# A change to a kernel

A Trainium2 kernel in raw Bass. Each change is traced through the code before it is run; then its result is given, and at the end why.

## The inputs

The reference program's inputs, by name, type and shape:

~~~text
x: float32 [8, 112, 256]
ctx_1024: float32 [8, 375, 256]
mask_Bx1xSxS2_ik1: int32 [8, 1, 112, 375]
L0_attn_Wa_w: float32 [256, 256]
L0_attn_Wa_b: float32 [256]
L0_attn_Wb_w: float32 [256, 256]
L0_attn_Wb_b: float32 [256]
L0_attn_Wo_w: float32 [256, 256]
L0_attn_Wo_b: float32 [256]
L0_attn_C_w: float32 [256, 256]
L0_attn_C_b: float32 [256]
L0_attn_ln_g: float32 [256]
L0_attn_ln_b: float32 [256]
L0_attn_f1_w: float32 [1024, 256]
L0_attn_f1_b: float32 [1024]
L0_attn_f2_w: float32 [256, 1024]
L0_attn_f2_b: float32 [256]
L0_attn_p_w: float32 [256, 256]
L0_attn_p_b: float32 [256]
L0_attn_head_weights: float32 [16]
L0_xattn_Wq: float32 [256, 256]
L0_xattn_bq: float32 [256]
L0_xattn_Wk: float32 [256, 256]
L0_xattn_bk: float32 [256]
L0_xattn_Wv: float32 [256, 256]
L0_xattn_bv: float32 [256]
L0_ffn_w_router: float32 [256, 8]
L0_ffn_w_gating: float32 [256, 8]
L0_ffn_w_gate: float32 [8, 256, 1024]
L0_ffn_w_up: float32 [8, 256, 1024]
L0_ffn_w_down: float32 [8, 1024, 256]
~~~

## The kernel

This version passes the check below. Parts that the changes do not touch are left out, as marked.

~~~python
import concourse.bass as bass
from concourse import mybir
from contextlib import ExitStack
F32 = mybir.dt.float32
F32R = mybir.dt.float32r
I32 = mybir.dt.int32
ALU = mybir.AluOpType
ACT = mybir.ActivationFunctionType
AX = mybir.AxisListType
B, S, D = 8, 112, 256
SK = 375
H, DH = 16, 16
P = 128
KB = D // P
T = B * S
HALF = T // 2
BH = B // 2
FF = 1024
NF = FF // P
E = 8
KT, NK = 125, 3
HH = H // KB
HG = 4
NG = H // HG
GP = HG * DH
MR = S + HH
VW = DH + 1
RING = 4
LEAD = RING - 1
LN_EPS = 1e-5
MASKED = -1e30
W_A, W_B, W_O, W_C, W_P, W_Q, W_K, W_V = range(8)
C_A, C_B, C_Q, C_K, C_F1, C_F2 = 0, 2, 4, 6, 8, 16
R_C, R_O, R_HEAD, R_G, R_B, R_P, R_V = range(7)
GATE_SCALE = 10.0 / (1.0 + 1.4901161193847656e-08)
TB = ((0, 1), (6, 7), (4, 5), (2, 3), (6, 7), (6,), (6,), (0, 1), (7, 1))
ZB, FB, PB = (0, 2), (4, 2), (4, 2)
QB = ((4, 5), (6, 6))
BESIDE = (2 * B * D + 4 * KB * T + BH * D + D + 6 * HALF + NF * D
# ... lines 40 to 44 left out
LAG = 2
def decoder_layer(nc, x, context, mask, square, ff1, ff2, columns, rows, router, gate, up, down, constants, out):
    ctx = ExitStack()
    with ctx:
        def sb(name, shape, dt=F32, to=ctx):
            return to.enter_context(nc.sbuf_tensor(name, shape, dt))
        def sem(name):
            return ctx.enter_context(nc.semaphore(name))
# ... lines 53 to 76 left out
        cw_dram = nc.dram_tensor("cw_dram", (E, T), F32, kind="Internal").ap()
        bank = ctx.enter_context(nc.psum_tensor("bank", [P, 8, 512], F32))
# ... lines 79 to 84 left out
        hT = sb("hT", [P, KB, T], to=one)
        uT = aT
        uhi, ulo = qhi, qlo
        zb = sb("zb", [S, BH, D], to=one)
        bsum = sb("bsum", [S, D], to=one)
        fT = sb("fT", [P, 2, HALF], to=one)
        fhi = sb("fhi", [P, 2, HALF], F32R, to=one)
        flo = sb("flo", [P, 2, HALF], F32R, to=one)
        w2lo = sb("w2lo", [P, 2, NF // 2 * D], F32R, to=one)
        one.close()
# ... lines 95 to 109 left out
        x1n, qf = (xn, x3), (bT, x3T)
        x1T = (nT[:, :, 0:HALF], x3T[:, :, 0:HALF])
        sb("beside", [P, BESIDE], to=two)
        for part in ("high", "low"):
# ... lines 114 to 116 left out
        qboth = sb("qboth", [P, 2, NG, S], to=two)
        vs = sb("vs", [KT, 2, NK, H, VW], to=two)
        mask_in = sb("mask_in", [S, 2, SK], I32, to=two)
        some = sb("some", [S, 2, 1], to=two)
        two.close()
        three = ctx.enter_context(ExitStack())
        x3hi, x3lo = qhi, qlo
        cwb = sb("cwb", [P, E, T], to=three)
        sg = sb("sg", [P, 2, T], to=three)
        hid = sb("hid", [P, T], to=three)
        hhi = sb("hhi", [P, 2, T], F32R, to=three)
        lg = sb("lg", [S, B, 2, E], to=three)
        lmax = sb("lmax", [S, B, 2], to=three)
        lsum = sb("lsum", [S, B, 2], to=three)
        cw = sb("cw", [S, B, E], to=three)
        cws = sb("cws", [S, B], to=three)
        cwT = sb("cwT", [E, T], to=three)
        sb("under_x3", [P, UNDER_X3], to=three)
        hlo = sb("hlo", [P, 2, T], F32R, to=three)
        yw = sb("yw", [P, KB, T], to=three)
        acc = sb("acc", [P, KB, T], to=three)
        three.close()
        in_x = [sem(f"in_x{n}") for n in range(2)]
        in_consts, in_rows, in_ab, in_oc, in_pq, in_kv, in_router = map(
            sem, ("in_consts", "in_rows", "in_ab", "in_oc", "in_pq", "in_kv", "in_router"))
        in_ff = [sem(f"in_ff{n}") for n in range(2)]
        in_ctx = [sem(f"in_ctx{n}") for n in range(2)]
        in_mask = [sem(f"in_mask{n}") for n in range(2)]
        in_w = [sem(f"in_w{n}") for n in range(2)]
        out_cw, in_cw, out_done = sem("out_cw"), sem("in_cw"), sem("out_done")
        var_ready, rstd_ready, norm_ready = sem("var_ready"), sem("rstd_ready"), sem("norm_ready")
        dve_step = sem("dve_step")
        pool_step = sem("pool_step")
        turned, turned_out = sem("turned"), sem("turned_out")
        ab_done, a_ready, b_ready, h_ready = sem("ab_done"), sem("a_ready"), sem("b_ready"), sem("h_ready")
        z_done, z_ready, zb_ready, u_ready = sem("z_done"), sem("z_ready"), sem("zb_ready"), sem("u_ready")
        ffw_hi, ffw_lo, u_split = sem("ffw_hi"), sem("ffw_lo"), sem("u_split")
        fhi_ready = sem("fhi_ready")
        f1_done, gelu_ready, f_split, f2_done, v_ready = (
            sem("f1_done"), sem("gelu_ready"), sem("f_split"), sem("f2_done"), sem("v_ready"))
        p_done, x1_ready, q_done, q_float, q_ready = (
            sem("p_done"), sem("x1_ready"), sem("q_done"), sem("q_float"), sem("q_ready"))
        kv_done, khi_ready, kv_out, mb_ready, mb_some = (
            sem("kv_done"), sem("khi_ready"), sem("kv_out"), sem("mb_ready"), sem("mb_some"))
        qboth_ready, qb_ready, s_done, max_ready = (
            sem("qboth_ready"), sem("qb_ready"), sem("s_done"), sem("max_ready"))
        maxT_done, maxT_out, weighed_ready = sem("maxT_done"), sem("maxT_out"), sem("weighed_ready")
        st_done, exp_done, pv_done, o_out, o_step = (
            sem("st_done"), sem("exp_done"), sem("pv_done"), sem("o_out"), sem("o_step"))
        att_consts = sem("att_consts")
        passed = sem("passed")
        x3_float, x3_split, lg_done, soft_exp, lg_ready, cw_ready, cwT_done, cwT_ready = map(
            sem, ("x3_float", "x3_split", "lg_done", "soft_exp", "lg_ready", "cw_ready", "cwT_done", "cwT_ready"))
        w_hi, w_lo, g_done, u_done, silu_ready, h_float, hhi_ready, h_split = map(
            sem, ("w_hi", "w_lo", "g_done", "u_done", "silu_ready", "h_float", "hhi_ready", "h_split"))
        chunk_used, y_out, acc_done, fin_done, fin_out = map(
            sem, ("chunk_used", "y_out", "acc_done", "fin_done", "fin_out"))
        last_done, last_out, last_added0, last_added1 = map(
            sem, ("last_done", "last_out", "last_added0", "last_added1"))
        START = ((st_done, 4), (kv_out, 1), (max_ready, 2), (exp_done, 2), (pv_done, 2), (o_out, 1),
                 (maxT_done, 1), (maxT_out, 2), (weighed_ready, 4), (chunk_used, RING), (silu_ready, 1), (h_float, 2), (h_split, 1),
                 (y_out, 1), (acc_done, 3))
        def started(s):
            return sum(n for other, n in START if other is s)
        def at(eng, s, count):
            eng.wait_ge(s, count + started(s))
        def at_all(eng, *counts):
            for s, n in counts:
                at(eng, s, n)
                eng.sem_inc(passed, 1)
        def begin(eng, *sems):
            for s in sems:
                eng.sem_inc(s, started(s))
        def half(b):
            return slice(b * HALF, (b + 1) * HALF)
        def seq(b):
            return slice(b * S, (b + 1) * S)
        def pair(n):
            return bank[:, n:n + 2, 0:HALF]
# ... lines 196 to 198 left out
        def raw_part(slot, what):
            if what < 2:
                return raw[:, slot, what * 4 * D:(what + 1) * 4 * D].rearrange("p (k f) -> p k f", k=KB)
            return raw[:, slot, 8 * D:12 * D].rearrange("p (n d) -> p n d", n=4)
        def raw_chunk(slot, n, what):
            if what < 2:
                return raw_part(slot, what)[:, :, n * P:(n + 1) * P]
            return raw_part(slot, 2)[:, n, :]
        def chunk(w, r, what):
            part = w[:, r, what * 2 * P:(what + 1) * 2 * P]
            return part.rearrange("p (k f) -> p k f", k=KB) if what < 2 else part
        block = ctx.enter_context(nc.Block())
        @block.sync
# ... lines 212 to 224 left out
            def load_experts(e, s):
                f = slice(s * FF // 2, (s + 1) * FF // 2)
                n = slice(s * NF // 2, (s + 1) * NF // 2)
                sp.dma_start(raw_part(s, 0), gate_v[e, :, :, f]).then_inc(in_w[s], 16)
                sp.dma_start(raw_part(s, 1), up_v[e, :, :, f]).then_inc(in_w[s], 16)
                sp.dma_start(raw_part(s, 2), down_v[e, :, n, :]).then_inc(in_w[s], 16)
            def load_batch(b, s):
                sp.dma_start(cxt[:, s, :, :], context[b]).then_inc(in_ctx[s], 16)
                sp.dma_start(mask_in[:, s, :], mask[b]).then_inc(in_mask[s], 16)
# ... lines 234 to 260 left out
        def _(pool):
            count = [0]
            def link(ins):
                count[0] += 1
                ins.then_inc(pool_step, 1)
                pool.wait_ge(pool_step, count[0])
            begin(pool, weighed_ready, acc_done)
            link(pool.memset(nhalf[:, :], -0.5))
            def rsqrt(ln, part, bs=None):
                pool.wait_ge(var_ready, 2 * ln + part + 1)
                bs = bs or slice(part * BH, (part + 1) * BH)
                pool.tensor_tensor(rstd[:, ln, bs], var[:, ln, bs], nhalf[:, bs], ALU.pow).then_inc(rstd_ready, 1)
            rsqrt(0, 0)
            rsqrt(0, 1)
            def weight_low(n, c):
                hi, lo = ((w1hi, w1lo), (w2hi, w2lo))[n]
                pool.wait_ge(ffw_hi, 2 * n + c + 1)
                pool.tensor_tensor(lo[:, c, :], raw[:, n, c * FF:(c + 1) * FF], hi[:, c, :].bitcast(F32),
                                   ALU.subtract).then_inc(ffw_lo, 1)
            def add_ln_b(h):
                pool.wait_ge(z_ready, h + 1)
                if h:
                    pool.wait_ge(u_ready, h)
                pool.tensor_tensor(zb[:, :, :], zt[:, h * BH:(h + 1) * BH, :],
                                   rowv[0:S, R_B, :].unsqueeze(1).to_broadcast([S, BH, D]), ALU.add)\
                    .then_inc(zb_ready, 1)
            def hidden_low(f):
                pool.wait_ge(fhi_ready, f + 1)
                pool.tensor_tensor(flo[:, f % 2, :], fT[:, f % 2, :], fhi[:, f % 2, :].bitcast(F32),
                                   ALU.subtract).then_inc(f_split, 1)
            weight_low(0, 0)
            weight_low(0, 1)
            weight_low(1, 0)
            add_ln_b(0)
            rsqrt(1, 0)
            weight_low(1, 1)
            add_ln_b(1)
            rsqrt(1, 1)
            for f in range(2 * NF):
                hidden_low(f)
                if f == NF + 2:
                    rsqrt(2, 0)
            def spread(b, s, k):
                pool.wait_ge(qboth_ready, b + 1)
                for part, dst in enumerate(qb[s]):
                    for g in (2 * k, 2 * k + 1):
                        q = qboth[:, part, g, :].unsqueeze(1).to_broadcast([P, HG, S])
                        m = headmask.unsqueeze(2).to_broadcast([P, HG, S])
                        pool.tensor_tensor(dst[:, g, :, :], q, m, ALU.mult).then_inc(qb_ready, 1)
            def weigh_rows(b, k, first=False):
                at(pool, maxT_out, 2 * b + k + 1)
                if not first:
                    at(pool, st_done, 6 * (b - 1) + 3 * (k + 1))
                for i in range(2):
                    heads = slice(i * HG, (i + 1) * HG)
                    v = smaxT[:, k, :].unsqueeze(1).to_broadcast([MR, HG, S])
                    m = rowmask[0:MR, heads].unsqueeze(2).to_broadcast([MR, HG, S])
                    pool.tensor_tensor(weighed[:, k, heads, :], v, m, ALU.mult).then_inc(weighed_ready, 1)
            spread(0, 0, 0)
            spread(0, 0, 1)
            weigh_rows(0, 0, True)
            rsqrt(2, 1)
            def attend(b, s):
                at(pool, st_done, 6 * (b - 1) + 3)
                spread(b + 1, 1 - s, 0)
                weigh_rows(b, 1)
                at(pool, st_done, 6 * b)
                spread(b + 1, 1 - s, 1)
                weigh_rows(b + 1, 0)
            def split_low(e, n):
                at(pool, w_hi, 8 * e + n + 1)
                for what in range(3):
                    ins = pool.tensor_tensor(chunk(wlo, n % RING, what), raw_chunk(n // 4, n % 4, what),
                                             chunk(whi, n % RING, what).bitcast(F32), ALU.subtract)
                ins.then_inc(w_lo, 1)
            with pool.Fori(0, 3) as i:
# ... lines 337 to 345 left out
            def accumulate(e):
                for m in range(KB):
                    at(pool, y_out, KB * e + m + 1)
                    at(pool, acc_done, KB * e + m)
                    pool.tensor_tensor(acc[:, m, :], acc[:, m, :], yw[:, m, :], ALU.add).then_inc(acc_done, 1)
# ... lines 351 to 356 left out
            def expert(e, more):
                for n in range(LEAD, NF):
                    split_low(e, n)
                    if n == LEAD:
                        accumulate(e - 1)
                if more:
                    for n in range(LEAD):
                        split_low(e + 1, n)
# ... lines 365 to 368 left out
            for h in range(2):
                pool.wait_ge(last_out, 2 * h + 1)
                pool.tensor_tensor(acc[:, 0, half(h)], acc[:, 0, half(h)], yw[:, 0, half(h)], ALU.add)\
                    .then_inc(last_added0, 1)
        @block.scalar
        def _(act):
            begin(act, exp_done, maxT_out, silu_ready)
            def turn_out(n, dst):
                act.wait_ge(turned, n + 1)
                if len(TB[n]) == 1:
                    ins = act.activation(dst, bank[:, TB[n][0], 0:HALF], ACT.Copy)
                elif TB[n][1] == TB[n][0] + 1:
                    ins = act.activation(dst, pair(TB[n][0]), ACT.Copy)
                else:
                    for k in range(KB):
                        ins = act.activation(dst[:, k, :], bank[:, TB[n][k], 0:HALF], ACT.Copy)
                ins.then_inc(turned_out, 1)
            turn_out(0, nT[:, :, half(0)])
            act.wait_ge(in_consts, 32)
            for h in range(2):
                if h:
                    turn_out(1, nT[:, :, half(1)])
                for m in range(KB):
                    act.wait_ge(ab_done, 4 * h + m + 1)
                    act.activation(aT[:, m, half(h)], bank[:, 2 + m, 0:HALF], ACT.Tanh,
                                   bias=cols[:, C_A + m:C_A + m + 1]).then_inc(a_ready, 1)
            for n, hi in enumerate((w1hi, w2hi)):
                act.wait_ge(in_ff[n], 16)
                for c in range(2):
                    act.activation(hi[:, c, :], raw[:, n, c * FF:(c + 1) * FF], ACT.Copy).then_inc(ffw_hi, 1)
            def key_high(b, s, k, kbank=7):
                act.wait_ge(kv_done, 5 * b + k + 1)
                for i in range(2):
                    own = slice(i * GP, (i + 1) * GP)
                    ins = act.activation(keys[own, s, 2 * k + i, 0:SK], bank[own, kbank, 0:SK], ACT.Identity,
                                         bias=cols[own, C_K + k:C_K + k + 1])
                ins.then_inc(khi_ready, 1)
            key_high(0, 0, 0)
            act.wait_ge(h_ready, 4)
            turn_out(2, uT[:, :, half(0)])
            key_high(0, 0, 1, 6)
            def hidden_high(f):
                n = f % NF
                act.wait_ge(f1_done, f + 1)
                if f >= 2:
                    act.wait_ge(f_split, f - 1)
                act.activation(fT[:, f % 2, :], bank[:, f % 2, 0:HALF], ACT.Gelu,
                               bias=cols[:, C_F1 + n:C_F1 + n + 1]).then_inc(gelu_ready, 1)
                act.wait_ge(gelu_ready, f + 1)
                if f >= 2:
                    act.wait_ge(f2_done, f - 1)
                act.activation(fhi[:, f % 2, :], fT[:, f % 2, :], ACT.Copy).then_inc(fhi_ready, 1)
            for f in range(2 * NF):
                hidden_high(f)
                if f == 5:
                    turn_out(3, uT[:, :, half(1)])
                if f == NF + 5:
                    turn_out(4, x1T[0])
            def both(b):
                act.wait_ge(qb_ready, 8 * b)
                first_both(b)
            def first_both(b):
                for rows in (slice(0, GP), slice(GP, P)):
                    for i in range(2):
                        own = slice(i * GP, (i + 1) * GP)
                        ins = act.activation(qboth[rows, :, i:NG:2, :],
                                             qhl[own, :, :, bass.ds(b * S, S)].bitcast(F32), ACT.Copy)
                ins.then_inc(qboth_ready, 1)
            def max_out(b, k):
                at(act, maxT_done, 2 * b + k + 1)
                at(act, weighed_ready, 2 * (2 * b + k) - 2)
                act.activation(smaxT[:, k, :], bank[0:MR, 7, 0:S], ACT.Copy)\
                   .then_inc(maxT_out, 1)
            def exps(b, u):
                k, t = u // NK, u % NK
                at(act, st_done, 6 * b + u + 1)
                at(act, pv_done, 2 * b + k - 1)
                act.activation(prob[:, k, t, :].rearrange("p (g t) -> p g t", g=2),
                               bank[0:KT, 2 + 2 * (u % 2):4 + 2 * (u % 2), 0:HG * S], ACT.Exp).then_inc(exp_done, 1)
            act.wait_ge(q_ready, 1)
            first_both(0)
            max_out(0, 0)
            def split_high(e, n):
                c = 8 * e + n
                if n % 4 == 0:
                    act.wait_ge(in_w[n // 4], 48 * (e + 1))
                at(act, chunk_used, c + 1 - RING)
                for what in range(3):
                    ins = act.activation(chunk(whi, n % RING, what), raw_chunk(n // 4, n % 4, what), ACT.Copy)
                ins.then_inc(w_hi, 1)
            def attend(b, s, more, first=False):
                if more:
                    key_high(b + 1, 1 - s, 0)
                exps(b, 0)
                if more:
                    both(b + 1)
                exps(b, 1)
                if first:
                    turn_out(5, x1T[1][:, 0, :])
                    turn_out(6, x1T[1][:, 1, :])
                if not more:
                    split_high(0, 0)
                max_out(b, 1)
                exps(b, 2)
                if more:
                    key_high(b + 1, 1 - s, 1)
                exps(b, 3)
                if not more:
                    split_high(0, 1)
                    turn_out(7, x3T[:, :, half(0)])
                exps(b, 4)
                if more:
                    max_out(b + 1, 0)
                else:
                    split_high(0, 2)
                exps(b, 5)
            attend(0, 0, True, True)
            act.wait_ge(q_ready, 2)
            with act.Fori(0, 3) as i:
                for s in (1, 0):
                    attend(2 * i + 2 - s, s, True)
            attend(7, 1, False)
            turn_out(8, x3T[:, :, half(1)])
            def silu(e, n):
                f = 8 * e + n
                act.wait_ge(g_done, f + 1)
                at(act, h_float, f - 1)
                act.activation(sg[:, n % 2, :].rearrange("p (h t) -> p h t", h=2), pair(0), ACT.Silu)\
                   .then_inc(silu_ready, 1)
# ... lines 498 to 501 left out
            def weights_out():
                act.wait_ge(cwT_done, 1)
                act.activation(cwT[:, :].rearrange("e (h t) -> e h t", h=2), bank[0:E, 6:8, 0:HALF], ACT.Copy)\
               .then_inc(cwT_ready, 1)
            def expert(e, more, first=False):
                for n in range(NF):
                    if not (first and n == 0):
                        silu(e, n)
                    if first and n == 1:
                        weights_out()
                    if n < NF - LEAD:
                        split_high(e, n + LEAD)
                    elif more:
                        split_high(e + 1, n + LEAD - NF)
# ... lines 516 to 520 left out
        def _(dve):
            count = [0]
            def did(ins):
                count[0] += 1
                ins.then_inc(dve_step, 1)
            def sync():
                dve.wait_ge(dve_step, count[0])
            begin(dve, kv_out, max_ready, o_out, h_float, h_split, y_out)
            def sequences(h, bs):
                return range(bs.start, bs.stop) if bs else range(h * BH, (h + 1) * BH)
            def statistics(ln, h, src, bs=None):
                bs = sequences(h, bs)
                for b in bs:
                    did(dve.bn_stats(stats[:, ln, b, :], src[:, b, :]))
                sync()
                for b in bs:
                    did(dve.bn_aggr(mv[:, ln, b, :], stats[:, ln, b, :]))
                sync()
                dve.tensor_scalar(var[:, ln, bs.start:bs.stop], mv[:, ln, bs.start:bs.stop, 1], LN_EPS, None,
                                  ALU.add).then_inc(var_ready, 1)
            def normalize(ln, h, src, dst, bs=None):
                dve.wait_ge(rstd_ready, 2 * ln + h + 1)
                for b in sequences(h, bs):
                    did(dve.tensor_scalar(dst[:, b, :], src[:, b, :], mv[:, ln, b, 0:1], rstd[:, ln, b:b + 1],
                                          ALU.subtract, ALU.mult))
                sync()
            for h in range(2):
# ... lines 548 to 558 left out
            for h in range(2):
                for m in range(KB):
                    dve.wait_ge(ab_done, 4 * h + 2 + m + 1)
                    dve.tensor_scalar(bT[:, m, half(h)], bank[:, 4 + m, 0:HALF], cols[:, C_B + m:C_B + m + 1], None,
                                      ALU.add).then_inc(b_ready, 1)
                for m in range(KB):
                    dve.wait_ge(a_ready, 2 * h + m + 1)
                    first = aT[:, m, half(h)].rearrange("p (b t) -> p b t", b=BH)[:, :, 0:1]
                    did(dve.memset(first, 0.0))
                    sync()
                    dve.wait_ge(b_ready, 2 * h + m + 1)
                    dve.tensor_tensor_scan(hT[:, m, half(h)], aT[:, m, half(h)], bT[:, m, half(h)], 0.0,
                                           ALU.mult, ALU.add).then_inc(h_ready, 1)
            def key_low(b, s, k, kbank=7):
                dve.wait_ge(khi_ready, KB * b + k + 1)
                for i in range(2):
                    own, other = slice(i * GP, (i + 1) * GP), slice((1 - i) * GP, (2 - i) * GP)
                    ins = dve.scalar_tensor_tensor(
                        keys[other, s, 2 * k + i, 0:SK], bank[own, kbank, 0:SK], cols[own, C_K + k:C_K + k + 1],
                        keys[own, s, 2 * k + i, 0:SK].bitcast(F32), ALU.add, ALU.subtract)
                ins.then_inc(kv_out, 1)
            def values(b, s, t):
                dve.wait_ge(kv_done, 5 * b + KB + t + 1)
                dve.tensor_tensor(vs[:, s, t, :, 0:DH], bank[0:KT, 7, 0:D].rearrange("t (h d) -> t h d", h=H),
                                  rowv[:, R_V, :].rearrange("t (h d) -> t h d", h=H), ALU.add).then_inc(kv_out, 1)
            def mask_bias(b, s, loads, first=False):
                dve.wait_ge(in_mask[s], loads)
                if not first:
                    at(dve, st_done, 6 * (b - 1))
                dve.tensor_scalar(mbias[0:S, s, 0:SK], mask_in[:, s, :], 0.0, MASKED, ALU.is_equal, ALU.mult)\
                   .then_inc(mb_ready, 1)
                dve.wait_ge(mb_ready, b + 1)
                dve.tensor_reduce(some[:, s, :], mbias[0:S, s, 0:SK].bitcast(F32), AX.X, ALU.max).then_inc(mb_some, 1)
                dve.wait_ge(mb_some, 2 * b + 1)
                dve.tensor_scalar(some[:, s, :], some[:, s, :], -1.0, None, ALU.is_ge).then_inc(mb_some, 1)
            def z_of(h):
                for n in range(2):
                    dve.wait_ge(z_done, 2 * h + n + 1)
                    zs = slice(h * BH + 2 * n, h * BH + 2 * n + 2)
                    did(dve.tensor_tensor(zt[:, zs, :], bank[0:S, ZB[h] + n, :].rearrange("s (b d) -> s b d", b=2),
                                          bsum[:, :].unsqueeze(1).to_broadcast([S, 2, D]), ALU.add))
                sync()
                bs = slice(h * BH, (h + 1) * BH)
                did(dve.tensor_tensor(zt[:, bs, :], zt[:, bs, :],
                                      rowv[0:S, R_HEAD, :].unsqueeze(1).to_broadcast([S, BH, D]), ALU.mult))
                sync()
                dve.sem_inc(z_ready, 1)
            def u_of(h):
                statistics(1, h, zt)
                for b in range(h * BH, (h + 1) * BH):
                    did(dve.scalar_tensor_tensor(xn[:, b, :], zt[:, b, :], mv[:, 1, b, 0:1], rowv[0:S, R_G, :],
                                                 ALU.subtract, ALU.mult))
                sync()
                dve.wait_ge(rstd_ready, 2 + h + 1)
                dve.wait_ge(zb_ready, h + 1)
                for b in range(h * BH, (h + 1) * BH):
                    ins = dve.scalar_tensor_tensor(xn[:, b, :], xn[:, b, :], rstd[:, 1, b:b + 1],
                                                   zb[:, b - h * BH, :], ALU.mult, ALU.add)
                ins.then_inc(u_ready, 1)
            def split_u(h):
                dve.wait_ge(turned_out, 2 + h + 1)
                did(dve.tensor_copy(uhi[:, :, half(h)], uT[:, :, half(h)]))
                sync()
                dve.tensor_tensor(ulo[:, :, half(h)], uT[:, :, half(h)], uhi[:, :, half(h)].bitcast(F32),
                                  ALU.subtract).then_inc(u_split, 1)
            def v_of(h):
                dve.wait_ge(f2_done, NF * (h + 1))
                for m in range(KB):
                    dve.scalar_tensor_tensor(hT[:, m, half(h)], bank[:, FB[h] + m, 0:HALF],
                                             cols[:, C_F2 + m:C_F2 + m + 1], uT[:, m, half(h)],
                                             ALU.add, ALU.add).then_inc(v_ready, 1)
            def add_p(h, n):
                dve.wait_ge(p_done, 2 * h + n + 1)
                xb = slice(h * BH + 2 * n, h * BH + 2 * n + 2)
                did(dve.tensor_tensor(xs[:, xb, :], bank[0:S, PB[h] + n, :].rearrange("s (b d) -> s b d", b=2),
                                      xs[:, xb, :], ALU.add))
            def ln2(h):
                normalize(2, h, xs, x1n[h])
                dve.sem_inc(norm_ready, 1)
            def query(h, m):
                dve.wait_ge(q_done, 2 * h + m + 1)
                dve.tensor_scalar(qf[h][:, m, half(h)], bank[:, QB[h][m], 0:HALF], cols[:, C_Q + m:C_Q + m + 1],
                                  float(DH) ** -0.5, ALU.add, ALU.mult).then_inc(q_float, 1)
            def split_q(h):
                dve.wait_ge(q_float, 2 * h + 2)
                did(dve.tensor_copy(qhi[:, :, half(h)], qf[h][:, :, half(h)]))
                sync()
                dve.tensor_tensor(qlo[:, :, half(h)], qf[h][:, :, half(h)], qhi[:, :, half(h)].bitcast(F32),
                                  ALU.subtract).then_inc(q_ready, 1)
            z_of(0)
            u_of(0)
# ... lines 650 to 655 left out
                values(0, 0, t)
            split_u(1)
            dve.tensor_copy(smax[:, :, 0:S], ident[0:S, 0:S].unsqueeze(1).to_broadcast([S, KB, S]))\
               .then_inc(att_consts, 1)
            dve.memset(mbias[96:MR, :, :].bitcast(F32), -1.0).then_inc(att_consts, 1)
            dve.wait_ge(att_consts, 4)
            mask_bias(0, 0, 16, True)
            v_of(0)
            add_p(0, 0)
            add_p(0, 1)
            sync()
            statistics(2, 0, xs)
            ln2(0)
            query(0, 0)
            query(0, 1)
            split_q(0)
            def row_max(b, s, h):
                at_all(dve, (s_done, H * b + h + 2), (max_ready, H * b + h),
                       *([(maxT_done, 2 * (b - 1) + h // HH + 1)] if h % HH == 0 else []))
                for i in range(2):
                    dve.tensor_tensor_reduce(out=scored[:, i, :], in0=bank[0:S, i, 0:SK],
                                             in1=mbias[0:S, s, 0:SK].bitcast(F32), scale=1.0, scalar=3 * MASKED,
                                             op0=ALU.add, op1=ALU.max,
                                             accum_out=smax[:, h // HH, S + h % HH + i:S + h % HH + i + 1])\
                       .then_inc(max_ready, 1)
            def output(b, s):
                at(dve, pv_done, 2 * b + 2)
                o = bank[0:S, 6, 0:H * VW].rearrange("s (h v) -> s h v", h=H)
                dve.reciprocal(orec[:, :], o[:, :, DH]).then_inc(o_step, 1)
                dve.wait_ge(o_step, 3 * b + 1)
                dve.tensor_scalar(osum[:, :], orec[:, :], some[:, s, :], None, ALU.mult).then_inc(o_step, 1)
                dve.wait_ge(o_step, 3 * b + 2)
                dve.tensor_tensor(att[:, :, :], o[:, :, 0:DH], osum[:, :].unsqueeze(2).to_broadcast([S, H, DH]),
                                  ALU.mult).then_inc(o_step, 1)
                dve.wait_ge(o_step, 3 * b + 3)
                xb = xs[:, bass.ds(b, 1), :].rearrange("s o d -> s (o d)")
                dve.tensor_tensor(xb, xb, att[:, :, :].rearrange("s h d -> s (h d)"), ALU.add).then_inc(o_out, 1)
            v_of(1)
            add_p(1, 0)
            row_max(0, 0, 0)
            row_max(0, 0, 2)
            add_p(1, 1)
            row_max(0, 0, 4)
            row_max(0, 0, 6)
            sync()
            statistics(2, 1, xs)
            def attend(b, s, before, loads, first=False):
                key_low(b + 1, 1 - s, 0)
                for h in (8, 10, 12, 14):
                    row_max(b, s, h)
                    if first and h == 8:
                        ln2(1)
                if before:
                    output(b - 1, 1 - s)
                mask_bias(b + 1, 1 - s, loads)
                key_low(b + 1, 1 - s, 1)
                if first:
                    query(1, 0)
                row_max(b + 1, 1 - s, 0)
                if first:
                    query(1, 1)
                values(b + 1, 1 - s, 0)
                row_max(b + 1, 1 - s, 2)
                row_max(b + 1, 1 - s, 4)
                values(b + 1, 1 - s, 1)
                row_max(b + 1, 1 - s, 6)
                values(b + 1, 1 - s, 2)
            attend(0, 0, False, 16, True)
            split_q(1)
            with dve.Fori(0, 3) as i:
                for s in (1, 0):
                    b = 2 * i + 1 if s else 2 * i + 2
                    attend(b, s, True, 16 * (i + 2))
            def ln3(part):
                normalize(3, part, xs, x3, LN3_PARTS[part])
                dve.sem_inc(norm_ready, 1)
            def split_x3(h):
                dve.wait_ge(turned_out, 7 + h + 1)
                did(dve.tensor_copy(x3hi[:, :, half(h)], x3T[:, :, half(h)]))
                sync()
                dve.tensor_tensor(x3lo[:, :, half(h)], x3T[:, :, half(h)], x3hi[:, :, half(h)].bitcast(F32),
                                  ALU.subtract).then_inc(x3_split, 1)
            at(dve, o_out, BH)
            statistics(3, 0, xs, LN3_PARTS[0])
            for h in range(HH, H, 2):
                row_max(B - 1, 1, h)
            ln3(0)
            output(B - 2, 0)
# ... lines 744 to 753 left out
            def hidden(e, n):
# ... lines 755 to 764 left out
                dve.tensor_tensor(hlo[:, n % 2, :], hid[:, :], hhi[:, n % 2, :].bitcast(F32),
                                  ALU.subtract).then_inc(h_split, 1)
            hidden(0, 0)
            dve.wait_ge(lg_done, 1)
# ... lines 769 to 771 left out
            dve.tensor_tensor(lg[:, :, :, :].rearrange("s b j e -> s (b j) e"), logits.rearrange("s b j e -> s (b j) e"),
                              lmax[:, :, :].rearrange("s b j -> s (b j)").unsqueeze(2).to_broadcast([S, 2 * B, E]),
                              ALU.subtract).then_inc(lg_ready, 1)
            dve.wait_ge(soft_exp, 2)
            did(dve.tensor_reduce(lsum[:, :, :], lg[:, :, :, :], AX.X, ALU.add))
# ... lines 777 to 794 left out
            def weigh(e):
                at(dve, chunk_used, 8 * e + 8)
                for m in range(KB):
                    at(dve, acc_done, KB * (e - 1) + m + 1)
                    dve.tensor_tensor(yw[:, m, :].rearrange("p (h t) -> p h t", h=2), pair(4 + 2 * m),
                                      cwb[:, bass.ds(e, 1), :].rearrange("p o (h t) -> p (o h) t", h=2),
                                      ALU.mult).then_inc(y_out, 1)
# ... lines 802 to 809 left out
            for h in range(2):
                dve.wait_ge(last_done, h + 1)
                for m in range(KB):
                    at(dve, acc_done, KB * (E - 2) + m + 1)
                    dve.tensor_tensor(yw[:, m, half(h)], bank[:, 4 + 2 * m + h, 0:HALF],
                                      cwb[:, E - 1, half(h)], ALU.mult).then_inc(last_out, 1)
                dve.wait_ge(last_out, 2 * h + 2)
                dve.tensor_tensor(acc[:, 1, half(h)], acc[:, 1, half(h)], yw[:, 1, half(h)], ALU.add)\
                   .then_inc(last_added1, 1)
            for n in range(4):
# ... lines 820 to 823 left out
        def _(pe):
            begin(pe, st_done, pv_done, maxT_done, chunk_used)
            mm = pe.matmul
            def turn(n, src, h, some=range(BH), ks=range(KB)):
                for k in ks:
                    for b in some:
                        ins = pe.transpose(bank[:, TB[n][k - ks[0]], b * S:(b + 1) * S],
                                           src[:, h * BH + b, k * P:(k + 1) * P], ident[0:S, 0:S])
                if some[-1] == BH - 1:
                    ins.then_inc(turned, 1)
# ... lines 834 to 837 left out
            for h in range(2):
                pe.wait_ge(turned_out, h + 1)
                for j, w in enumerate((W_A, W_B)):
                    for m in range(KB):
                        if h:
                            pe.wait_ge((a_ready, b_ready)[j], m + 1)
                        for k in range(KB):
                            ins = mm(bank[:, 2 + 2 * j + m, 0:HALF], wsq[:, w, k, m * P:(m + 1) * P],
                                     nT[:, k, half(h)], start=k == 0, stop=k == KB - 1)
                        ins.then_inc(ab_done, 1)
                    if (h, j) == (0, 0):
                        pe.wait_ge(norm_ready, 2)
                        turn(1, xn, 1)
            pe.wait_ge(in_oc, 16)
            for h in range(2):
                pe.wait_ge(h_ready, 2 * h + 2)
                pe.wait_ge(turned_out, 2)
                for b in range(BH):
                    o = bank[0:S, ZB[h] + b // 2, (b % 2) * D:(b % 2 + 1) * D]
                    for n, (src, w) in enumerate(((nT, W_O), (hT, W_C))):
                        for k in range(KB):
                            ins = mm(o, src[:, k, seq(h * BH + b)], wsq[:, w, k, :],
                                     start=(n, k) == (0, 0), stop=(n, k) == (1, KB - 1))
                    if b % 2:
                        ins.then_inc(z_done, 1)
            def three_passes(outs, pairs):
                for o, ps in zip(outs, pairs):
                    n = 3 * len(ps)
                    i = 0
                    for whi_, wlo_, mhi, mlo in ps:
                        for w, m in ((whi_, mhi), (whi_, mlo), (wlo_, mhi)):
                            last = mm(o, w, m, start=i == 0, stop=i == n - 1)
                            i += 1
                return last
            def ff_up(f):
                h, n = divmod(f, NF)
                if f >= 2:
                    pe.wait_ge(gelu_ready, f - 1)
                w = slice(n * P, (n + 1) * P)
                three_passes([bank[:, f % 2, 0:HALF]],
                             [[(w1hi[:, k, w], w1lo[:, k, w], uhi[:, k, half(h)], ulo[:, k, half(h)])
                               for k in range(KB)]]).then_inc(f1_done, 1)
            def ff_down(f):
                h, n = divmod(f, NF)
                pe.wait_ge(f_split, f + 1)
                for m in range(KB):
                    w = slice((n % 4) * D + m * P, (n % 4) * D + (m + 1) * P)
                    for i, (wt, a) in enumerate(((w2hi, fhi), (w2hi, flo), (w2lo, fhi))):
                        ins = mm(bank[:, FB[h] + m, 0:HALF], wt[:, n // 4, w], a[:, f % 2, :],
                                 start=n == 0 and i == 0, stop=n == NF - 1 and i == 2)
                ins.then_inc(f2_done, 1)
            def p_of(h, b):
                o = bank[0:S, PB[h] + b // 2, (b % 2) * D:(b % 2 + 1) * D]
                for k in range(KB):
                    if b == 0:
                        pe.wait_ge(v_ready, 2 * h + k + 1)
                    ins = mm(o, hT[:, k, seq(h * BH + b)], wsq[:, W_P, k, :], start=k == 0, stop=k == KB - 1)
                if b % 2:
                    ins.then_inc(p_done, 1)
            def query(h, m):
                pe.wait_ge(turned_out, 5 + 2 * h)
                if (h, m) == (1, 1):
                    pe.wait_ge(q_float, 3)
                for k in range(KB):
                    ins = mm(bank[:, QB[h][m], 0:HALF], wsq[:, W_Q, k, m * P:(m + 1) * P], x1T[h][:, k, :],
                             start=k == 0, stop=k == KB - 1)
                ins.then_inc(q_done, 1)
            def key_value(b, s, g, loads=None, turned_before=True, kbank=7):
                if loads is not None:
                    pe.wait_ge(in_ctx[s], loads)
                at(pe, kv_out, 5 * b + (g if kbank == 7 else 0))
                if g < KB and turned_before:
                    at(pe, maxT_out, 2 * b + g - 1)
                for k in range(KB):
                    c = cxt[:, s, k, :]
                    if g < KB:
                        ins = mm(bank[:, kbank, 0:SK], wsq[:, W_K, k, g * P:(g + 1) * P], c,
                                 start=k == 0, stop=k == KB - 1)
                    else:
                        t = g - KB
                        ins = mm(bank[0:KT, 7, 0:D], c[:, t * KT:(t + 1) * KT], wsq[:, W_V, k, :],
                                 start=k == 0, stop=k == KB - 1)
# ... lines 920 to 949 left out
            def score(b, s, h):
                if h % HH == 0:
                    at(pe, kv_out, 5 * b + 1 + h // HH)
                    at(pe, qb_ready, 8 * b + h // HH * 4 + 2)
                at(pe, max_ready, H * b + h - 1)
                g, j = h // HG, h % HG
                mm(bank[0:S, h % 2, 0:SK + 1], qb[s][0][:, g, j, :], keys[:, s, g, :], start=True, stop=True)\
                    .then_inc(s_done, 1)
            def turn_max(b, k, last=False):
                at(pe, max_ready, H * b + HH * (k + 1))
                at(pe, kv_out, 5 * b + 5 + (k == 1 and not last))
                pe.transpose(bank[0:MR, 7, 0:S], smax[:, k, :], ident[0:S, 0:S])\
                  .then_inc(maxT_done, 1)
            def scores_t(b, s, u, i):
                k, t = u // NK, u % NK
                if i == 0:
                    at(pe, exp_done, 6 * b + u - 1)
                    if t == 0:
                        at(pe, qb_ready, 8 * b + 4 * k + 4)
                ks = slice(t * KT, (t + 1) * KT)
                o = bank[0:KT, 2 + 2 * (u % 2) + i, 0:HG * S]
                g = 2 * k + i
                mm(o, keys[:, s, g, ks], qb[s][0][:, g, :, :].rearrange("p h t -> p (h t)"), start=True, stop=False)
                mm(o, keys[:, s, g, ks], qb[s][1][:, g, :, :].rearrange("p h t -> p (h t)"), start=False, stop=False)
                if t == 0:
                    at(pe, weighed_ready, 2 * (2 * b + k) + i + 1)
                ins = mm(o, mbias[:, s, ks],
                         weighed[:, k, i * HG:(i + 1) * HG, :].rearrange("p h t -> p (h t)"), start=False, stop=True)
                if i:
                    ins.then_inc(st_done, 1)
            def weighted(b, s, k, heads):
                if heads[0] == 0:
                    at(pe, exp_done, 6 * b + 3 * k + 3)
                    if k == 0:
                        at(pe, o_out, b)
                        at(pe, kv_out, 5 * b + 5)
                for j in heads:
                    h = k * HH + j
                    for t in range(NK):
                        ins = mm(bank[0:S, 6, h * VW:(h + 1) * VW], prob[:, k, t, j * S:(j + 1) * S],
                                 vs[:, s, t, h, :], start=t == 0, stop=t == NK - 1)
                if heads[-1] == HH - 1:
                    ins.then_inc(pv_done, 1)
            pe.wait_ge(att_consts, 4)
            pe.wait_ge(mb_ready, 1)
            def first_pair(h):
                score(0, 0, h)
                score(0, 0, h + 1)
            p_of(1, 0)
            for b in range(1, BH):
                p_of(1, b)
                first_pair(2 * b - 2)
            first_pair(6)
            turn_max(0, 0)
            def turn_x1(k):
                pe.wait_ge(norm_ready, 4)
                if k:
                    pe.wait_ge(turned_out, 6)
                turn(5 + k, x3, 1, ks=(k,))
            def attend(b, s, before, more, loads):
                def pair(h):
                    score(b, s, h)
                    score(b, s, h + 1)
                def next_pair(h):
                    if more:
                        score(b + 1, 1 - s, h)
                        score(b + 1, 1 - s, h + 1)
                def next_group(g):
                    if more:
                        key_value(b + 1, 1 - s, g, loads if g == 0 else None)
                def former(*heads):
                    if before:
                        weighted(b - 1, 1 - s, 1, heads)
                    elif heads in ((3,), (5,)):
                        turn_x1(heads[0] // 5)
                def now(*heads):
                    weighted(b, s, 0, heads)
                next_group(0)
                scores_t(b, s, 0, 0)
                pair(8)
                scores_t(b, s, 0, 1)
                former(0)
                scores_t(b, s, 1, 0)
                former(1)
                pair(10)
                scores_t(b, s, 1, 1)
                former(2)
                former(3)
                pair(12)
                scores_t(b, s, 2, 0)
# ... lines 1040 to 1079 left out
            with pe.Fori(0, 3) as i:
                for s in (1, 0):
                    b = 2 * i + 1 if s else 2 * i + 2
                    attend(b, s, True, True, 16 * (i + 2))
            attend(7, 1, True, False, None)
# ... lines 1085 to 1087 left out
            def gates(h):
                for b in range(h * BH, (h + 1) * BH):
                    for k in range(KB):
                        ins = mm(bank[0:S, 4, b * 2 * E:(b + 1) * 2 * E], x3T[:, k, seq(b)], wrt[:, k, :],
                                 start=k == 0, stop=k == KB - 1)
                if h:
                    ins.then_inc(lg_done, 1)
            def gate_up(e, n, j, halves=(0, 1)):
                f = 8 * e + n
                if halves[0] == 0:
                    if j == 0:
                        at(pe, w_lo, f + 1)
                        at(pe, silu_ready, f)
                    else:
                        at(pe, h_float, f)
                wh, wl = chunk(whi, n % RING, j), chunk(wlo, n % RING, j)
                ins = three_passes([bank[:, 2 * j + h, 0:HALF] for h in halves],
                                   [[(wh[:, k, :], wl[:, k, :], x3hi[:, k, half(h)], x3lo[:, k, half(h)])
                                     for k in range(KB)] for h in halves])
                if halves[-1] == 1:
                    ins.then_inc((g_done, u_done)[j], 1)
            def expert_down(e, n, first=False):
# ... lines 1110 to 1113 left out
                for m in range(KB):
# ... lines 1115 to 1117 left out
                    for h in range(2):
                        for i, (w, a) in enumerate(((wh, hhi), (wh, hlo), (wl, hhi))):
                            ins = mm(bank[:, 4 + 2 * m + h, 0:HALF], w[:, ms], a[:, n % 2, half(h)],
                                     start=n == 0 and i == 0, stop=n == NF - 1 and i == 2)
                ins.then_inc(chunk_used, 1)
            def last_down():
                n = NF - 1
                at(pe, h_split, 8 * E)
                wh, wl = chunk(whi, n % RING, 2), chunk(wlo, n % RING, 2)
                for h in range(2):
                    for m in range(KB):
                        ms = slice(m * P, (m + 1) * P)
                        for i, (w, a) in enumerate(((wh, hhi), (wh, hlo), (wl, hhi))):
                            ins = mm(bank[:, 4 + 2 * m + h, 0:HALF], w[:, ms], a[:, n % 2, half(h)],
                                     start=False, stop=i == 2)
                    ins.then_inc(last_done, 1)
            def expert(e):
                for n in range(NF):
                    gate_up(e, n, 0)
                    gate_up(e, n, 1)
                    if n:
                        expert_down(e, n - 1)
                    else:
                        expert_down(e - 1, NF - 1)
            pe.wait_ge(x3_split, 1)
# ... lines 1143 to 1175 left out
def kernel(**inputs):
# ... lines 1177 to 1179 left out
    def get(name):
        return np.asarray(inputs[name])
    def block1(name):
        return get("L0_attn_" + name)
    def in_blocks(w):
        return w.reshape(-1, P, w.shape[1]).transpose(1, 0, 2)
# ... lines 1186 to 1211 left out
    args = [nc.dram_tensor(n, a.shape, mybir.dt.from_np(a.dtype), kind="ExternalInput").ap() for n, a in arrays.items()]
    y = nc.dram_tensor("y", (B, S, D), F32, kind="ExternalOutput").ap()
# ... lines 1214 to 1217 left out
~~~

## The check

Each version is built for the chip and then run in the instruction-level simulator with its race detector on. The run must end, and the outputs must be finite and agree with the reference within bounds. A version can fail by a data race, a semaphore race, a deadlock, NaN or inf, wrong values, a read of memory that it has not written, or a refusal by the build. The simulator fills memory that was never written with NaN and refuses most reads of bytes that still belong to an earlier tile.

## Change 1, to the kernel above

~~~diff
--- before.py
+++ after.py
@@ -151,7 +151,7 @@
         ab_done, a_ready, b_ready, h_ready = sem("ab_done"), sem("a_ready"), sem("b_ready"), sem("h_ready")
         z_done, z_ready, zb_ready, u_ready = sem("z_done"), sem("z_ready"), sem("zb_ready"), sem("u_ready")
         ffw_hi, ffw_lo, u_split = sem("ffw_hi"), sem("ffw_lo"), sem("u_split")
-        fhi_ready = sem("fhi_ready")
+        fhi_ready, last_f_split = sem("fhi_ready"), sem("last_f_split")
         f1_done, gelu_ready, f_split, f2_done, v_ready = (
             sem("f1_done"), sem("gelu_ready"), sem("f_split"), sem("f2_done"), sem("v_ready"))
         p_done, x1_ready, q_done, q_float, q_ready = (
@@ -296,7 +296,7 @@
             weight_low(1, 1)
             add_ln_b(1)
             rsqrt(1, 1)
-            for f in range(2 * NF):
+            for f in range(2 * NF - 1):
                 hidden_low(f)
                 if f == NF + 2:
                     rsqrt(2, 0)
@@ -418,12 +418,6 @@
                 if f >= 2:
                     act.wait_ge(f2_done, f - 1)
                 act.activation(fhi[:, f % 2, :], fT[:, f % 2, :], ACT.Copy).then_inc(fhi_ready, 1)
-            for f in range(2 * NF):
-                hidden_high(f)
-                if f == 5:
-                    turn_out(3, uT[:, :, half(1)])
-                if f == NF + 5:
-                    turn_out(4, x1T[0])
             def both(b):
                 act.wait_ge(qb_ready, 8 * b)
                 first_both(b)
@@ -434,6 +428,15 @@
                         ins = act.activation(qboth[rows, :, i:NG:2, :],
                                              qhl[own, :, :, bass.ds(b * S, S)].bitcast(F32), ACT.Copy)
                 ins.then_inc(qboth_ready, 1)
+            for f in range(2 * NF):
+                if f == NF + 5:
+                    turn_out(4, x1T[0])
+                if f == 2 * NF - 1:
+                    act.wait_ge(q_ready, 1)
+                    first_both(0)
+                hidden_high(f)
+                if f == 5:
+                    turn_out(3, uT[:, :, half(1)])
             def max_out(b, k):
                 at(act, maxT_done, 2 * b + k + 1)
                 at(act, weighed_ready, 2 * (2 * b + k) - 2)
@@ -445,8 +448,6 @@
                 at(act, pv_done, 2 * b + k - 1)
                 act.activation(prob[:, k, t, :].rearrange("p (g t) -> p g t", g=2),
                                bank[0:KT, 2 + 2 * (u % 2):4 + 2 * (u % 2), 0:HG * S], ACT.Exp).then_inc(exp_done, 1)
-            act.wait_ge(q_ready, 1)
-            first_both(0)
             max_out(0, 0)
             def split_high(e, n):
                 c = 8 * e + n
@@ -690,12 +691,15 @@
                 dve.wait_ge(o_step, 3 * b + 3)
                 xb = xs[:, bass.ds(b, 1), :].rearrange("s o d -> s (o d)")
                 dve.tensor_tensor(xb, xb, att[:, :, :].rearrange("s h d -> s (h d)"), ALU.add).then_inc(o_out, 1)
+            dve.wait_ge(fhi_ready, 2 * NF)
+            dve.tensor_tensor(flo[:, 1, :], fT[:, 1, :], fhi[:, 1, :].bitcast(F32), ALU.subtract)\
+               .then_inc(last_f_split, 1)
             v_of(1)
+            row_max(0, 0, 0)
             add_p(1, 0)
-            row_max(0, 0, 0)
             row_max(0, 0, 2)
+            row_max(0, 0, 4)
             add_p(1, 1)
-            row_max(0, 0, 4)
             row_max(0, 0, 6)
             sync()
             statistics(2, 1, xs)
@@ -879,7 +883,10 @@
                                for k in range(KB)]]).then_inc(f1_done, 1)
             def ff_down(f):
                 h, n = divmod(f, NF)
-                pe.wait_ge(f_split, f + 1)
+                if f < 2 * NF - 1:
+                    pe.wait_ge(f_split, f + 1)
+                else:
+                    pe.wait_ge(last_f_split, 1)
                 for m in range(KB):
                     w = slice((n % 4) * D + m * P, (n % 4) * D + (m + 1) * P)
                     for i, (wt, a) in enumerate(((w2hi, fhi), (w2hi, flo), (w2lo, fhi))):
@@ -995,11 +1002,11 @@
             def first_pair(h):
                 score(0, 0, h)
                 score(0, 0, h + 1)
+            first_pair(0)
             p_of(1, 0)
             for b in range(1, BH):
                 p_of(1, b)
-                first_pair(2 * b - 2)
-            first_pair(6)
+                first_pair(2 * b)
             turn_max(0, 0)
             def turn_x1(k):
                 pe.wait_ge(norm_ready, 4)
~~~

### Trace

1. Hunks in order.
- Semaphores: adds `last_f_split`.
- Pool: `hidden_low(f)` now runs for f = 0..14, so `f_split` ends at 15.
- ACT, removal: the `hidden_high` loop leaves its old place.
- ACT, insertion: the loop follows `first_both`. `turn_out(4, ...)` (banks 6, 7 to nT) comes before f = 13 instead of after it, and `wait q_ready 1; first_both(0)` (qhl to qboth) comes before f = 15.
- ACT, removal: the old `q_ready` wait and `first_both(0)` after the loop.
- DVE: waits `fhi_ready` 16, writes flo[:, 1], increments `last_f_split`, then `v_of(1)`. `row_max` 0 and 4 move ahead of the two `add_p` calls.
- PE `ff_down`: f = 15 waits `last_f_split`.
- PE: `first_pair(0)` (banks 0, 1) precedes `p_of(1, 0)`, and later pairs are 2b.

2. The last split. Operands are SBUF fT and fhi with an F32R output in SBUF, the form `split_u` uses on DVE: legal. Who last touched flo[:, 1]? Pool wrote it at f = 13 and `ff_down(13)` read it. ACT at f = 15 waits `f_split` 14 before the gelu and `f2_done` 14 before writing fhi[:, 1]. `fhi_ready` 16 therefore carries both, and it carries gelu 15's write of fT[:, 1], since ACT waits `gelu_ready` 16 before the copy. The new write is ordered.

3. The reader. `ff_down(15)` waits `last_f_split` 1, a single increment by the subtraction itself. It also reads fhi[:, 1]; DVE passed `fhi_ready` 16 before issuing, so that is carried across. `ff_down(14)` waits `f_split` 15, which Pool's f = 14 supplies. ACT's largest `f_split` wait is 14. No printed wait asks for 16. Counts agree.

4. Does the new DVE wait close a cycle? DVE stands at `fhi_ready` 16 after `split_q(0)`, which already increments `q_ready`. ACT at f = 15 needs `q_ready` 1, then `f1_done` 16, `f_split` 14 and `f2_done` 14. None comes from DVE after its new wait. DVE's path to `split_q(0)` is `v_of(0)` (`f2_done` 8), `add_p(0, 0..1)`, statistics, and `ln2(0)` with `rstd_ready` 5. Pool gives that after `hidden_low(10)`, which needs only `fhi_ready` 11. Pool then runs to f = 14 with `fhi_ready` 15, before ACT's new `q_ready` wait. No cycle among these three engines.

5. PE's part of that path: does it reach `turn(4)` and `query(0, m)` in time? `turn_out(4)` before f = 13 needs `turned` 5. `ff_up(15)` waits `gelu_ready` 14 and `ff_down(13)` waits `f_split` 14, so `turn(4)` must stand ahead of both. `query(0, 0)` and `query(0, 1)` must stand ahead of `ff_down(15)`. Their calls are in the left-out lines 920 to 949, so this order cannot be read. The printed definitions are consistent with it: `query` waits `turned_out` 5 on banks 4 and 5, separate from banks 0 to 3, which the f-loop uses in half 1. This remains an open dependence, not a shown fault.

6. `first_both(0)` early. It reads sequence 0 of qhl, in half 0, while uhi and ulo (the same storage as qhi and qlo) are still read by `ff_up(15)` at half 1: disjoint columns. `split_q(0)` wrote half 0 and signalled `q_ready`.

7. qboth is now written before `hidden_high(15)`, and qb may be written beside it. Could they sit on FF buffers? Formerly ACT's write already ran with `ff_down(15)` unordered, so sharing bytes with fhi[:, 1], flo[:, 1] or the columns of w2lo that it reads would already be a race in a version that passes. Storage read only by `ff_up(15)` is a remaining question. `beside` spans terms including `6 * HALF` (fT, fhi, flo) and `NF * D` (w2lo), so qboth is laid beyond these; where w1hi and w1lo lie is left out. If the queries stand behind `ff_up(15)`, the Trainium skill's TensorE page closes it: matmuls start and complete in program order, and `q_ready` follows the query. No overlap can be shown.

8. Pool's `spread(0, 0, 0)` waits `qboth_ready` 1. It now follows `hidden_low(14)` and may overlap f = 15. Its destination qb[0] was likewise unordered with `ff_down(15)` before. `qb_ready` counts are unchanged: two per part per call.

9. PE `first_pair(0)`. Score 0 writes bank 0 and score 1 writes bank 1, last read by gelu 14 and gelu 15 on ACT. Formerly `v_ready` 3 in `p_of(1, 0)` stood ahead. Does anything replace it? `ff_down(15)` must be earlier in PE's stream, being outside the printed code after `att_consts`. It waits `last_f_split`, hence `fhi_ready` 16, hence both gelus complete. The banks are free. Score 0 also waits `kv_out` 1 and `qb_ready` 2; `mb_ready` 1 is waited above. The operands exist.

10. Interleave by hand. PE: pair 0, p 0, p 1, pair 2, p 2, pair 4, p 3, pair 6. DVE: `v_of(1)`, max 0, `add_p(1, 0)`, max 2, max 4, `add_p(1, 1)`, max 6.
- Max 0 needs `s_done` 2: pair 0 is issued before any `v_ready` wait.
- `add_p(1, 0)` needs `p_done` 3, after p 1, which needs only `v_ready` 4.
- Scores 2 and 3 need `max_ready` 1 and 2, from max 0.
- Scores 4 and 5 need 3 and 4, from max 2, which follows `add_p(1, 0)`, already met.
- p 3 raises `p_done` 4. Scores 6 and 7 need 5 and 6, from max 4, which precedes `add_p(1, 1)`.
- `turn_max(0, 0)` needs `max_ready` 8, from max 6.
All meet, and the loop ends on h = 6 with eight scores.

11. PSUM neighbours: `p_of(1, b)` uses banks 2 and 3, which `v_of(1)` reads. The wait `v_ready` 3 remains ahead of its first write to bank 2, and `v_ready` 4, also waited at b = 0, ahead of its first write to bank 3. Scores use banks 0 and 1 only, so max 0 on DVE beside `p_of` on PE touches different banks. smax is initialised before `att_consts`.

12. Later reuse of fT, fhi and flo: Pool's last read there is f = 14 and DVE's is the new split. `v_of(1)` waits `f2_done` 16, behind `ff_down(15)`, so DVE work such as `ln2(1)` is ordered after every reader.

13. Weighing: the riskiest new access is `first_pair(0)` on banks 0 and 1, closed by `pe.wait_ge(last_f_split, 1)` through `fhi_ready` 16. The remaining exposure is the PE order in step 5, which would deadlock if the queries came after `ff_down(15)`. Printed lines show no fault, so a pass is expected.

Verdict before the run: it passes the check (chance of passing: 76 in 100).

### Result

The version passed the check.

## Why change 1 passed

A near version failed with a semaphore race:

~~~text
SemaphoreRace: DVE (I-1347) increments semaphore 141:f_split from 15 to 16 and is not ordered after PE (I-2469)'s wait for it >= 15, which can be met by Pool (I-239) (incremented it to 15) and also by this update: on hardware the wait may pass after either.
~~~

From that version to this one:

~~~diff
--- before.py
+++ after.py
@@ -152,5 +152,5 @@
         z_done, z_ready, zb_ready, u_ready = sem("z_done"), sem("z_ready"), sem("zb_ready"), sem("u_ready")
         ffw_hi, ffw_lo, u_split = sem("ffw_hi"), sem("ffw_lo"), sem("u_split")
-        fhi_ready = sem("fhi_ready")
+        fhi_ready, last_f_split = sem("fhi_ready"), sem("last_f_split")
         f1_done, gelu_ready, f_split, f2_done, v_ready = (
             sem("f1_done"), sem("gelu_ready"), sem("f_split"), sem("f2_done"), sem("v_ready"))
@@ -694,5 +694,5 @@
             dve.wait_ge(fhi_ready, 2 * NF)
             dve.tensor_tensor(flo[:, 1, :], fT[:, 1, :], fhi[:, 1, :].bitcast(F32), ALU.subtract)\
-               .then_inc(f_split, 1)
+               .then_inc(last_f_split, 1)
             v_of(1)
             row_max(0, 0, 0)
@@ -884,5 +884,8 @@
             def ff_down(f):
                 h, n = divmod(f, NF)
-                pe.wait_ge(f_split, f + 1)
+                if f < 2 * NF - 1:
+                    pe.wait_ge(f_split, f + 1)
+                else:
+                    pe.wait_ge(last_f_split, 1)
                 for m in range(KB):
                     w = slice((n % 4) * D + m * P, (n % 4) * D + (m + 1) * P)
~~~

The change moves the last hidden split from Pool to DVE. The place that could most easily break is the completion count of that split. Pool now raises `f_split` only to 15 (`for f in range(2 * NF - 1)`), and PE's `ff_down(14)` waits `f_split` for 15. DVE's subtraction is ordered after `fhi_ready` 16, which ACT's f = 15 step reaches after `f2_done` 14, not 15. That step also waits `f1_done` 16, and where PE runs `ff_up(15)` relative to `ff_down(14)` is not printed; the message shows that nothing puts DVE's increment after PE's wait for 15, and ACT's `f_split` wait in that step, for 14, does not put it after Pool's increment to 15 either.

In the near version DVE increments `f_split` itself, from 15 to 16. The message names exactly this: PE's wait for 15 "can be met by Pool (I-239)" and also by DVE's update. Two engines then feed one count and an early DVE increment could stand in for Pool's.

`.then_inc(last_f_split, 1)` with `pe.wait_ge(last_f_split, 1)` gives DVE's increment its own semaphore, so each wait has one possible producer. The rule comes from the message. The data itself is ordered by `dve.wait_ge(fhi_ready, 2 * NF)` before the split and by the new wait before `ff_down(15)` reads flo[:, 1].

On a chip. No chip run of this version is shown, and a pass in the simulator leaves that open.

The trace in hindsight. The forecast was right. Steps 2 to 4 decided it: step 3 notes "a single increment by the subtraction itself" and that PE's `f_split` waits stop at 15, though it never asks why sharing `f_split` would fail. Steps 5, 7 and 9 rested on left-out lines for PE's order of queries and `ff_down(15)` and for buffer placement. The pass settles, for the simulator, the deadlock doubt of step 5 and the overlap doubt of step 7. Step 10's interleave recounts correctly: `p_done` 3 and 4, `max_ready` 8.

To carry over. When one iteration of a counted producer loop moves to another engine, check whether its increment is ordered, for every wait for a lower count on that semaphore, after the wait or after the increments that the wait counts; if it is ordered after neither, a semaphore of its own removes the ambiguity.
